# A change to a kernel

A Trainium2 kernel in raw Bass. Each change is traced through the code before it is run; then its result is given, and at the end why.

## The inputs

From the reference program:

~~~python
kernel_name = 'mk_conv_preact_d4_conv_nchw64_r2_9d4c15'
~~~

The reference program's inputs, by name, type and shape:

~~~text
x: float32 [2, 32, 64, 64]
L0_conv_conv_w: float32 [32, 32, 3, 3]
L0_conv_off_w: float32 [18, 32, 3, 3]
L0_conv_off_b: float32 [18]
L0_conv_mask_w: float32 [9, 32, 3, 3]
L0_conv_mask_b: float32 [9]
L0_conv_gamma: float32 [32]
L0_conv_beta: float32 [32]
L1_conv_weight: float32 [32, 32, 1, 1]
L1_conv_alpha_x: float32 []
L1_conv_alpha_w: float32 []
L2_conv_offset_w: float32 [18, 32, 3, 3]
L2_conv_offset_b: float32 [18]
L2_conv_deform_w: float32 [32, 32, 3, 3]
L2_conv_deform_b: float32 [32]
L3_conv_w1: float32 [32, 32]
L3_conv_b1: float32 [32]
L3_conv_w2: float32 [32, 32]
L3_conv_b2: float32 [32]
L3_conv_w3: float32 [32, 32]
L3_conv_b3: float32 [32]
~~~

## The kernel

This version passes the check below. Parts that the changes do not touch are left out, as marked.

~~~python
import concourse.bass as bass
from concourse import mybir
from contextlib import ExitStack
F32 = mybir.dt.float32
BF16 = mybir.dt.bfloat16
I32 = mybir.dt.int32
U32 = mybir.dt.uint32
ALU = mybir.AluOpType
ACT = mybir.ActivationFunctionType
AXIS_X = mybir.AxisListType.X
B, C, H, W = 2, 32, 64, 64
N = H * W
TAPS = 9
P = 128
TILES = N // P
GRID = H + 1
PITCH = W + 2
QPIX = -(-GRID * PITCH // P) * P
QTILES = QPIX // P
BLK = 512
NBLK = N // BLK
CORNERS = 4
# ... lines 23 to 30 left out
SLOTS = 4
# ... lines 32 to 38 left out
DENSE_TILES = 11
GATHERED = (TILES - DENSE_TILES, TILES)
FIRST_OF = (0, GATHERED[0])
STEPS = DENSE * TAPS
TILE_AT = {n: i for i, n in enumerate(n for n in range(1, STEPS - 1) if n not in (5, 7, 14, 21))}
PAIRS = TILES // 2
KEY_QUADS = TILES // 4
FIRST_MERGED = 4
MERGED = (PAIRS - FIRST_MERGED) // 2
MAXIMA = 32
# ... lines 49 to 52 left out
FIRST_FILLS = 16
FILLS_BESIDE = [[0, 1, 2], [3, 4, 5], [6, 7, 8], [9, 10], [11, 12], [13, 14], [15], []]
# ... lines 55 to 60 stand in the diff
    ctx = ExitStack()
    with ctx:
        def sb(name, shape, dt=F32):
            return ctx.enter_context(nc.sbuf_tensor(name, shape, dt))
        def sem(name):
            return ctx.enter_context(nc.semaphore(name))
# ... lines 67 to 72 left out
        x_of = [xs[C * b:C * b + C, :] for b in range(B)]
# ... lines 74 to 76 left out
        at = 2 * TAPS * CHUNK
# ... lines 78 to 90 left out
        scratch = sb("scratch", [P, 4096])
        work = sb("probs_and_weighted", [P, 4 * BLK + CORNERS * TAPS * C])
        keys = [work[:, KEY_QUADS * P * b:KEY_QUADS * P * (b + 1)] for b in range(B)]
        weighted = work[:, 4 * BLK:4 * BLK + CORNERS * TAPS * C]
        tile_data = sb("tile_data", [P, SLOTS * TAPS * CORNERS * C + B * TILES * TAPS * CORNERS])
        gathered = tile_data[:, 0:SLOTS * TAPS * CORNERS * C].rearrange("p (u n) -> p u n", u=SLOTS)
        corner_w = tile_data[:, SLOTS * TAPS * CORNERS * C:].rearrange("p (t k) -> p t k", t=B * TILES)
        q_rep = (y_all[:, 0:N], arena[:, 0:N])
# ... lines 99 to 105 stand in the diff
        conv_stats = sb("conv_stats", [B * C, NBLK, 6])
        row_w = tile_data[:, SLOTS * TAPS * CORNERS * C:]
        row_dist = tile_data[:, 0:B * TILES * TAPS * ROWS4].rearrange("p (n j) -> p n j", j=ROWS4)
        first_row = work[:, 0:TILES * TAPS].rearrange("p (t k) -> p t k", t=TILES)
        in_rows = work[:, TILES * TAPS:(B + 1) * TILES * TAPS]
        in_rows_off = work[:, (B + 1) * TILES * TAPS:(2 * B + 1) * TILES * TAPS]
# ... lines 112 to 121 left out
        ones = sb("ones", [P, P])
# ... lines 123 to 143 left out
        psum = ctx.enter_context(nc.psum_tensor("psum", [P, 8, BLK], F32))
# ... lines 145 to 155 left out
        pos, floor_i, floor_f, above = ([y_all[:, N * b + k * CO:N * b + (k + 1) * CO] for b in range(B)] for k in range(4))
        floor_i = [f.bitcast(I32) for f in floor_i]
# ... lines 158 to 163 stand in the diff
        band_int = band_int.bitcast(I32)
        chunk = 3 * BLK
        band_x, band_id = ([y_all[:, (2 * u + k) * chunk:(2 * u + k + 1) * chunk].rearrange("p (t n) -> p t n", t=3)
                            for u in range(2)] for k in range(2))
        conv_parts = scratch[0:3 * C, 2 * chunk:2 * chunk + BLK]
        band_sel = scratch[:, 0:2 * chunk].rearrange("p (u j n) -> p u j n", u=2, j=BAND_PAIRS)
        band_prod = work[:, 0:chunk].rearrange("p (m n) -> p m n", m=ROW_SETS)
# ... lines 171 to 175 left out
        f3 = [flat_quads[:, at:at + values].rearrange("p (t c) -> p t c", t=TILES)
              for at in (0, B * QPIX - values)]
        probs = flat_quads[:, values:values + 2 * 4 * BLK].rearrange("p (u n) -> p u n", u=2)
# ... lines 179 to 215 left out
        parts_added = sem("conv_parts_added"); dense_read = sem("dense_read")
        gathers = [sem(f"gathers_{u}") for u in range(SLOTS)]
        tile_steps = sem("tile_steps"); samples = sem("samples_ready"); turned = sem("samples_turned")
        vals_and_weights = sem("vals_and_weights_ready"); first_weights = sem("first_weights_taken"); outs = sem("outs_done"); outs_read = sem("outs_read")
# ... lines 220 to 223 left out
        g3_ready = sem("g3_ready"); filled = sem("bank_filled"); high_taken = sem("high_taken"); fill_read = sem("fill_read")
        weights_spread = sem("weights_spread"); rest_cols = sem("rest_columns"); q_ready = sem("q_ready")
# ... lines 226 to 232 stand in the diff
                            if (dy == 1 or sy == 0) and (dx == 1 or sx == 0)]) for sy in range(2) for sx in range(2)]
        N_CONST = 16 * (9 * DEFORMS + 11)
        NM_STEPS, SUM_STEPS = 5, 6
        def lin(n, scale=1, off=0):
            var, step, start = n
            if isinstance(var, int):
                return (var * step + start) * scale + off
            return var * (step * scale) + (start * scale + off)
        def wait(eng, semaphore, value):
            if not isinstance(value, int) or value > 0:
                eng.wait_ge(semaphore, value)
        NORM_0, NORM_BN, NORM_1, NORM_2, NORM_3 = 0, 1, 2, 3, 4
        BOTH = slice(0, B * C)
        IMAGE = [slice(C * b, C * b + C) for b in range(B)]
# ... lines 247 to 263 left out
        def fill_kind(n):
            if n < NBLK:
                return "k", n
            if n == NBLK or n > NBLK + 6:
                return "q", max(0, n - NBLK - 6)
# ... lines 269 to 275 stand in the diff
            return FILLS_BESIDE[t], range(c, c + SCORED_BESIDE[t])
        FILL_AT = [(NBLK - 2, d) for d in range(1, KEY_QUADS)] + [(NBLK - 1, d) for d in range(KEY_QUADS)]
        PARTS_BANK, ADDED_BANK, TURNED_BANK = 3, 4, 4
        def mix_bank(b, ky):
            return 3 * b + ky
        TURN_BANK = (6, 7)
# ... lines 282 to 301 left out
        def taken(b, fills):
            var, stp, start = fills
# ... lines 304 to 308 left out
        def fill_ahead(b, j):
            var, stp, start = j
            return (var, stp, start + FIRST_FILLS + FILLS * b)
        def before(b, j):
# ... lines 313 to 318 stand in the diff
            return MERGED_SCORED if tiles else SCORED
        @block.sync
        def _(sp):
            for h in range(2):
                for b in range(B):
                    here = slice(N // 2 * h, N // 2 * (h + 1))
                    sp.dma_start(x_of[b][:, here], x[b].rearrange("c h w -> c (h w)")[:, here]).then_inc(x_loaded[h], 16)
# ... lines 326 to 338 left out
            for b in range(B):
                sp.dma_start(col[IMAGE[b], 2:3], conv2_b).then_inc(consts_loaded, 16)
# ... lines 341 to 395 left out
            for b in range(B):
                sp.wait_ge(x_final, NBLK * (b + 1))
                sp.dma_start(out[b].rearrange("c h w -> c (h w)"), x_of[b]).then_inc(out_stored, 16)
            sp.wait_ge(out_stored, 16 * B)
        @block.gpsimd
        def _(pool):
            steps = [0]
            def const(ins, ready=None):
# ... lines 404 to 406 left out
                if ready is not None:
                    pool.sem_inc(ready, 1)
# ... lines 409 to 470 left out
            def far_table():
# ... lines 472 to 474 left out
                stored, part_of = 0, QPIX * CORNERS * C // P // 4
# ... lines 476 to 493 left out
            for d in range(DEFORMS):
# ... lines 495 to 512 left out
                for b in range(B):
# ... lines 514 to 518 left out
                    with pool.Fori(1 if b == 0 else 0, GATHERED[b] // SLOTS) as i:
                        for u in range(SLOTS):
                            slot = (FIRST_OF[b] + u) % SLOTS
                            await_samples((i, SLOTS, FIRST_OF[b] + u - SLOTS))
                            gather(quad_table[1][b], gathered[:, slot, :], slot, gathers[slot])
# ... lines 524 to 529 stand in the diff
            def step(ins):
                count[0] += 1
                ins.then_inc(dve, 1)
                v.wait_ge(dve, count[0])
            def normalise(n, rows, known, gammas=None):
                v.bn_aggr(mv[rows, n, 0:2], known).then_inc(var_ready, 1)
                v.wait_ge(dev_ready, n + 1)
                if gammas is None:
                    step(v.reciprocal(norm[rows, n, 0:1], mv[rows, n, 2:3]))
                    v.scalar_tensor_tensor(norm[rows, n, 1:2], mv[rows, n, 0:1], -1.0, norm[rows, n, 0:1],
                                           ALU.mult, ALU.mult).then_inc(norm_ready, 1)
                else:
# ... lines 542 to 545 left out
                    v.tensor_tensor(norm[rows, n, 1:2], norm[rows, n, 1:2], gammas[1], ALU.add).then_inc(norm_ready, 1)
# ... lines 547 to 574 left out
            def indices(b):
# ... lines 576 to 587 left out
                v.scalar_tensor_tensor(index_f[:, mine, :], ff[:, :, :, 0], float(PITCH), ff[:, :, :, 1],
                                       ALU.mult, ALU.add).then_inc(indexed, 1)
# ... lines 590 to 698 left out
            def far_pair(n):
# ... lines 700 to 705 left out
                for b in range(B):
                    v.wait_ge(rows_mixed, lin(n, 3, 3))
                    wait(v, halved[b] if b else l0_samples[b], lin(n))
                    at = lin(n, 1, TILES * b)
                    v.tensor_tensor(
# ... lines 711 to 713 left out
                        [:, :, :, None].to_broadcast([P, TAPS, CORNERS, C]), ALU.mult).then_inc(weighed[b], 3)
# ... lines 715 to 717 left out
            def l0_group_stats(g):
                var, stp, start = g
# ... lines 720 to 740 left out
            def corner_products(n, weights, corners_of):
                wait(v, samples, lin(n))
                v.tensor_tensor(
# ... lines 744 to 746 left out
                    [:, :, :, None].to_broadcast([P, TAPS, CORNERS, C]), ALU.mult).then_inc(tile_steps, 1)
            def corner_sums(n, u):
                v.wait_ge(tile_steps, lin(n, 2, 1))
                half = 2 * TAPS * C
# ... lines 751 to 753 left out
                wait(v, turned, lin(n, 1, -1))
                v.tensor_tensor(sampled[:, u, :], weighted[:, 0:half // 2], weighted[:, half // 2:half], ALU.add)\
                    .then_inc(samples, 1)
            def weight_corners(b, pair, u, copied=True):
                var, stp, start = pair
# ... lines 759 to 762 left out
                if copied:
                    wait(v, vals_and_weights, lin(tile_no(b, pair, u)))
# ... lines 765 to 768 left out
            def finish(b, pair, u):
                v.wait_ge(outs, lin(tile_no(b, pair, u), 1, 1))
                var, stp, start = pair
                at = lin((var, 2 * stp, 2 * start + u), P)
                here = slice(at, at + P) if isinstance(at, int) else bass.ds(at, P)
                v.scalar_tensor_tensor(x_of[b][:, here], psum[IMAGE[b], SAMPLES, 0:P], col[IMAGE[b], 2:3], x_of[b][:, here],
                                       ALU.add, ALU.add).then_inc(outs_read, 1)
            def finished_block_stats(b, j):
                var, stp, start = j
                v.wait_ge(outs_read, lin(j, 4, FIRST_OF[b] + 4))
# ... lines 779 to 781 left out
            def place_bands():
# ... lines 783 to 794 left out
                band_step(v.tensor_scalar(band_no, band_no, 0.5, 1.0 / SPAN, ALU.add, ALU.mult))
                band_step(v.tensor_copy(band_int, band_no))
                band_step(v.tensor_copy(over, band_int))
                band_step(v.tensor_tensor(band_no, over, band_no, ALU.is_gt))
# ... lines 799 to 805 stand in the diff
            def select_bands(n):
                v.wait_ge(band_hat_x, n + 1)
# ... lines 808 to 816 left out
            def weigh_bands(n, m):
# ... lines 818 to 822 left out
                v.tensor_tensor(band_prod[:, m, 0:w], psum[:, m, 0:w], hat_y[n % 2][:, m, 0:w], ALU.mult).then_inc(band_prods, 1)
            def finish_dense(i):
                v.wait_ge(parts_added, i + 1)
                j = NBLK - DENSE + i
                w = width(TAPS * i)
                here = slice(BLK * j + BLK - w, BLK * j + BLK)
                v.scalar_tensor_tensor(x_of[0][:, here], psum[0:C, ADDED_BANK, 0:w], col[0:C, 2:3], x_of[0][:, here],
                                       ALU.add, ALU.add).then_inc(dense_read, 1)
# ... lines 831 to 834 left out
                v.bn_stats(kept[:, 6 * j:6 * j + 6], x_of[0][:, here]).then_inc(finished_stat, 1)
            def dense_and_tiles():
                v.wait_ge(first_weights, 1)
                select_bands(0)
                before = None
                for n in range(STEPS):
# ... lines 841 to 855 left out
                    if before is not None:
# ... lines 857 to 859 left out
                        if before == GATHERED[0] - 1:
                            v.wait_ge(outs_read, GATHERED[0])
                            v.wait_ge(dense_read, 1)
                            j, kept = before // 4, stats[IMAGE[0], :, :].rearrange("p j k -> p (j k)")
                            v.bn_stats(kept[:, 6 * j:6 * j + 6], x_of[0][:, BLK * j:BLK * j + BLK]).then_inc(finished_stat, 1)
# ... lines 865 to 869 left out
                    before = tile
                finish_dense(DENSE - 1)
            def add_relu():
                for q in range(4):
                    here = slice(N // 4 * q, N // 4 * (q + 1))
                    v.wait_ge(bn_out, q + 1)
                    v.tensor_tensor(xs[:, here], xs[:, here], ys[:, here], ALU.add).then_inc(relu_added, 1)
# ... lines 877 to 892 left out
            def l1_sign_ste(b):
                v.wait_ge(l1_tanh, b + 1)
                step(v.tensor_tensor(l1_sign_q[:, b, :], l1_sign_q[:, b, :], l1_tanh_q[:, b, :], ALU.subtract))
                v.tensor_tensor(l1_sign_q[:, b, :], l1_sign_q[:, b, :], l1_tanh_q[:, b, :], ALU.add).then_inc(l1_signs, 1)
# ... lines 897 to 902 left out
            def l3_variance():
                v.wait_ge(finished_stat, NBLK)
                v.bn_aggr(mv[IMAGE[0], NORM_3, 0:2], stats[IMAGE[0], 0:NBLK, :]).then_inc(var_ready, 1)
            def l3_normed():
# ... lines 907 to 909 left out
                v.scalar_tensor_tensor(norm[rows, n, 1:2], mv[rows, n, 0:1], -1.0, norm[rows, n, 0:1],
                                       ALU.mult, ALU.mult).then_inc(norm_ready, 1)
# ... lines 912 to 915 left out
            def read_fill(b, n, block=None):
# ... lines 917 to 920 left out
                here = slice(lo, lo + BLK) if isinstance(lo, int) else bass.ds(lo, BLK)
                fills = n if isinstance(n, tuple) else (0, 0, n + FILLS * b)
                bank = psum[:, fill_bank(b, n), :]
                if kind in "qk":
# ... lines 925 to 929 left out
                    v.scalar_tensor_tensor(dst, dst, keep_rest[:, c:c + 1], bank, ALU.mult, ALU.add).then_inc(fill_read, 1)
# ... lines 931 to 940 left out
            def prepare_image_1(j, s):
# ... lines 942 to 946 left out
                if (j, s) == (NBLK - 2, 1):
# ... lines 948 to 950 left out
                    v.scalar_tensor_tensor(norm[rows, n, 1:2], mv[rows, n, 0:1], -1.0, norm[rows, n, 0:1],
                                           ALU.mult, ALU.mult).then_inc(norm_ready, 1)
# ... lines 953 to 957 left out
            def queries(b, j, off=0):
                var, stp, start = j
                return (var, stp, start + NBLK * b + off)
            def largest(b, j, chunks):
                for c in chunks:
                    v.wait_ge(chunk_scored, lin(queries(b, j), MAXIMA, c + 1))
                    v.reduce_max(maxes[:, c // NBLK, c % NBLK:c % NBLK + 1], psum[:, FREE + c % 2, :], AXIS_X)\
                        .then_inc(maxed, 1)
            def negated(b, j):
                q = queries(b, j)
                v.wait_ge(maxed, lin(q, MAXIMA, MAXIMA))
                wait(v, nm_mm, lin(q))
# ... lines 970 to 982 left out
            def sum_part(b, j, k):
                q = queries(b, j)
                total, inverse, quotient = att_sum[:, 0, :], att_sum[0:C, 1, :], att_sum[IMAGE[b], 2, :]
                if k == 0:
                    v.wait_ge(sums_copied, lin(q, 1, 1))
                    v.tensor_tensor(total, att_halves[:, 0, :], att_halves[:, 1, :], ALU.add).then_inc(sum_steps, 1)
                    v.wait_ge(sum_steps, lin(q, SUM_STEPS, 1))
                elif k <= 4:
                    part_of = slice(P * (k - 1), P * k)
                    v.reciprocal(inverse[:, part_of], att_sum[C:2 * C, 0, part_of]).then_inc(sum_steps, 1)
                elif k == 5:
                    v.wait_ge(sum_steps, lin(q, SUM_STEPS, 5))
                    v.tensor_tensor(quotient, total[0:C, :], inverse, ALU.mult).then_inc(sum_steps, 1)
                else:
                    v.wait_ge(sum_steps, lin(q, SUM_STEPS, 6))
# ... lines 998 to 1003 stand in the diff
                wait(v, scored, lin(queries(b, j), 2 * KEY_QUADS))
                at = lin(j, BLK)
                here = slice(at, at + BLK) if isinstance(at, int) else bass.ds(at, BLK)
# ... lines 1007 to 1012 stand in the diff
                if last and b == 0:
                    b_next, nxt = 1, (0, 0, 0)
                scored_at = scored_in(b, last, tiles)
                more = sum(scored_at) > 0
                for s in range(KEY_QUADS):
                    if prepare is not None:
                        prepare(s)
                    if tiles and s % 2 == 0 and s:
                        finish(1, *merged_pair(j, s // 2 - 1))
# ... lines 1022 to 1035 stand in the diff
                        finished_block_stats(1, (var, stp, start + FIRST_MERGED // 2))
            def attention(b):
                v.wait_ge(residuals, 1 + 4 * b)
                if b == 0:
                    assert MERGED == NBLK - 2
                    attend(b, (0, 0, 0), first=True, tiles=True, ahead=True)
                    with v.Fori(1, MERGED) as j:
# ... lines 1043 to 1047 left out
                else:
                    read_fill(1, FIRST_FILLS - 1)
                    attend(b, (0, 0, 0), ahead=True)
                    with v.Fori(1, NBLK - 2) as j:
# ... lines 1052 to 1059 stand in the diff
                    v.wait_ge(x_loaded[2 * j // NBLK], 16 * B)
                block_stats(j)
# ... lines 1062 to 1101 left out
            first = (0, 0, 0)
# ... lines 1103 to 1124 left out
        def _(act):
# ... lines 1126 to 1130 left out
            def take_sums():
                for k in range(NBLK):
                    j = 2 * (k % 4) + k // 4
                    act.wait_ge(block_stat, 2 * NBLK + k + 1)
                    act.activation(xs[:, BLK * j:BLK * j + BLK], psum[0:B * C, j, :], ACT.Identity).then_inc(l1_added, 1)
# ... lines 1136 to 1146 left out
            def copy_offsets(b, h):
                act.wait_ge(convs, 2 * b + h + 1)
                act.activation(flat_0[:, b, h, :], psum[:, 2 * b + h, :], ACT.Identity).then_inc(convs_copied, 1)
# ... lines 1150 to 1231 left out
            def hats_of_bands(x, y):
# ... lines 1233 to 1246 left out
                if x < STEPS:
                    act.wait_ge(band_dist_x, x + 1)
                    act.activation(across, across, ACT.Relu, scale=-1.0, bias=ones[:, 0:1]).then_inc(band_hat_x, 1)
                if 0 <= y < STEPS:
                    act.wait_ge(band_dist_y, y + 1)
                    down = hat_y[y % 2][:, :, 0:width(y)]
                    act.activation(down, down, ACT.Relu, scale=-1.0, bias=ones[:, 0:1]).then_inc(band_hat_y, 1)
            def copy_parts(i):
                act.wait_ge(band_convs, TAPS * (i + 1))
                w = width(TAPS * i)
                act.activation(conv_parts[:, 0:w], psum[0:3 * C, PARTS_BANK, 0:w], ACT.Identity).then_inc(parts_copied, 1)
            def dense_and_tiles():
# ... lines 1259 to 1264 left out
                for n in range(STEPS):
                    hats_of_bands(n + 2, n + 1)
                    if TILE_AT.get(n - 1) is not None:
                        before = TILE_AT[n - 1]
# ... lines 1269 to 1272 left out
            def l1_normed():
# ... lines 1274 to 1276 left out
                for q in range(2, 4):
                    act.activation(l1_normed_q[C * q:C * q + C, 1, :], x_of[1][:, N // 4 * q:N // 4 * (q + 1)], ACT.Identity,
                                   scale=norm[IMAGE[1], NORM_1, 0:1], bias=norm[IMAGE[1], NORM_1, 1:2]).then_inc(l1_g_rest, 1)
# ... lines 1280 to 1285 left out
            def take_fill(b, n, block=None):
# ... lines 1287 to 1292 left out
                here = slice(lo, lo + BLK) if isinstance(lo, int) else bass.ds(lo, BLK)
# ... lines 1294 to 1298 left out
                act.activation((qa if kind == "q" else ka)[b][:, here], bank, ACT.Identity).then_inc(high_taken, 1)
            def l3_residual():
                act.wait_ge(g3_ready, 1)
                act.activation(x_of[0], x_of[0], ACT.Identity, scale=one_more[IMAGE[0], :],
                               bias=norm[IMAGE[0], NORM_3, 1:2]).then_inc(residuals, 1)
            def prepare_image_1(j, s):
# ... lines 1305 to 1316 left out
                if j == NBLK - 1 and 3 <= s < 7:
                    quarter = slice(N // 4 * (s - 3), N // 4 * (s - 2))
                    act.wait_ge(g3_ready, 5)
                    act.activation(x_of[1][:, quarter], x_of[1][:, quarter], ACT.Identity, scale=one_more[rows, :],
                                   bias=norm[rows, n, 1:2]).then_inc(residuals, 1)
            def copy_sums(b, j):
                var, stp, start = j
# ... lines 1324 to 1346 stand in the diff
                    if prepare is not None:
                        prepare(s)
                    if tiles and s % 2 == 0:
                        tile(1, *merged_pair(j, s // 2))
            def attention(b):
                if b == 0:
                    act.preload_act_table(ACT.Exp)
                    attend(b, (0, 0, 0), first=True, tiles=True, ahead=True)
                    with act.Fori(1, MERGED) as j:
                        attend(b, (j, 1, 0), tiles=True, ahead=True)
                    for j in range(MERGED, NBLK):
                        attend(b, (0, 0, j), last=j == NBLK - 1, prepare=lambda s, j=j: prepare_image_1(j, s))
                else:
                    take_fill(1, FIRST_FILLS - 1)
                    attend(b, (0, 0, 0), ahead=True)
                    with act.Fori(1, NBLK - 2) as j:
# ... lines 1363 to 1370 stand in the diff
            mask(0)
            act.wait_ge(consts_made, 2)
# ... lines 1373 to 1385 left out
            for q in range(4):
                here = slice(N // 4 * q, N // 4 * (q + 1))
# ... lines 1388 to 1415 left out
        def _(pe):
# ... lines 1417 to 1469 left out
            def turn_0(n, b):
# ... lines 1471 to 1475 left out
                for g in range(3):
                    turned_to, part_of = psum[0:3 * C, TURN_BANK[b], P * g:P * g + P], slice(3 * C * g, 3 * C * g + 3 * C)
# ... lines 1478 to 1518 left out
            def rows(b):
                if b:
                    pe.wait_ge(bands_copied, BAND_PAIRS)
                for g in range(9):
                    wait(pe, rows_copied, 9 * b + g - 3)
# ... lines 1524 to 1527 left out
            def turn(b, pair, u):
                n = tile_no(b, pair, u)
                pe.wait_ge(samples, lin(n, 1, 1))
                wait(pe, outs_read, lin(n))
# ... lines 1532 to 1542 left out
            def turn_bands():
                by_corner = ident[:, :].rearrange("p (q c) -> p q c", q=CORNERS)
                pe.wait_ge(rows_copied, 9)
                for j in range(BAND_PAIRS):
                    for band in (2 * j, 2 * j + 1):
                        part_of = slice(W * (band % 2), W * (band % 2) + W)
# ... lines 1549 to 1574 left out
            def add_parts(i):
                pe.wait_ge(parts_copied, i + 1)
# ... lines 1577 to 1583 stand in the diff
                pe.wait_ge(conv_rep_loaded, 64)
                pe.wait_ge(stack_made, 1)
                before = None
                for n in range(STEPS):
# ... lines 1588 to 1598 left out
                    before = TILE_AT.get(n)
# ... lines 1600 to 1607 left out
            def l1_products(b, k):
# ... lines 1609 to 1613 left out
                for h in range(2):
                    here = slice(BLK * h, BLK * h + BLK)
# ... lines 1616 to 1621 left out
            def fill(b, n, block=None):
                kind, at = ("q", None) if block is not None else fill_kind(n)
                if block is None:
                    block = (0, 0, at)
                fills = n if isinstance(n, tuple) else (0, 0, n + FILLS * b)
                bank = fill_bank(b, n)
                if b or isinstance(n, tuple):
                    pe.wait_ge(fill_read, lin(fills))
                elif n >= 4:
                    pe.wait_ge(fill_read, n - 3)
                if kind in "qk":
                    lo = lin(block, BLK)
                    here = slice(lo, lo + BLK) if isinstance(lo, int) else bass.ds(lo, BLK)
                    last = pe.matmul(psum[:, bank, :], w_rep[:, 0 if kind == "q" else 1, :, :].rearrange("p r c -> p (r c)"),
                                     g2[0:C + 1, here], start=True, stop=True)
                elif kind in "pr":
                    c = C if kind == "p" else 2 * C
                    for r in range(4):
                        last = pe.matmul(psum[C * r:C * r + C, bank, :].rearrange("p (m n) -> p m n", m=4),
                                         w123_sb[:, c:c + C],
                                         g2[0:C + 1, :].rearrange("p (m r n) -> p m r n", r=4, n=P)[:, 4 * at:4 * at + 4, r, :],
                                         start=True, stop=True)
                else:
                    pe.wait_ge(fill_read, FILLS * b + n - 1)
                    for m in range(4):
                        last = pe.transpose(psum[:, bank, P * m:P * m + P], packed_values[:, 4 * at + m, :], ident[:, :])
                last.then_inc(filled, 1)
            def prepare_image_1(j, s):
                if (j, s) in FILL_AT:
                    n = FILL_AT.index((j, s))
                    if n == 0:
                        pe.wait_ge(outs_read, sum(GATHERED))
# ... lines 1654 to 1656 left out
            def score_chunks(b, j, chunks):
                var, stp, start = j
                n = (var, stp * MAXIMA, (start + NBLK * b) * MAXIMA)
                for c in chunks:
                    wait(pe, maxed, lin(n, 1, c - 1))
# ... lines 1662 to 1666 left out
            def turn_maxima(b, j):
                var, stp, start = j
                pe.wait_ge(nm_ready, lin((var, stp, start + NBLK * b), 1, 1))
                for t in range(4):
                    last = pe.matmul(psum[:, FREE, P * t:P * t + P], nm_parts[:, t, :, :].rearrange("p r k -> p (r k)"),
                                     ident_h[:, :], start=True, stop=True)
                last.then_inc(nm_mm, 1)
            def weigh(b, j, s, half):
# ... lines 1675 to 1680 stand in the diff
                                     probs[:, s % 2, BLK * i:BLK * i + BLK], start=s == 0 and half == 0,
# ... lines 1682 to 1689 stand in the diff
                    b_next, nxt = 1, (0, 0, 0)
                scored_at = scored_in(b, last, tiles)
                more = sum(scored_at) > 0
                c = 0
                for s in range(KEY_QUADS):
                    n = (var, KEY_QUADS * stp, KEY_QUADS * (start + NBLK * b) + s)
                    wait(pe, probs_ready, lin(n, 2))
                    if s == 0:
                        pe.wait_ge(q_ready, lin((var, stp, start + NBLK * b), 1, 1))
# ... lines 1699 to 1702 left out
                    if s == 0:
                        pe.wait_ge(nm_rows, lin((var, stp, start + NBLK * b), 1, 1))
# ... lines 1705 to 1710 left out
                    if m and c == 0:
                        if b_next != b:
                            pe.wait_ge(fill_read, FILLS + NBLK + 1)
                        else:
                            pe.wait_ge(fill_read, lin(j, 1, FILLS * b + FIRST_FILLS) if b or tiles else FILLS)
# ... lines 1716 to 1726 stand in the diff
                    for half in range(2):
                        if weighing:
                            weigh(*earlier, half)
                        score_chunks(b_next, nxt, range(cuts[1 + half], cuts[2 + half]))
                    c += m
                    if tiles and s % 2 == 0:
                        turn(1, *merged_pair(j, s // 2))
                    if tiles and s % 2 == 1:
# ... lines 1735 to 1742 stand in the diff
                if b == 0:
                    pe.wait_ge(fill_read, FIRST_FILLS)
                    attend(b, (0, 0, 0), first=True, tiles=True, ahead=True)
                    with pe.Fori(1, MERGED) as j:
                        attend(b, (j, 1, 0), tiles=True, ahead=True)
                    for j in range(MERGED, NBLK):
                        attend(b, (0, 0, j), last=j == NBLK - 1, prepare=lambda s, j=j: prepare_image_1(j, s))
                else:
                    pe.wait_ge(fill_read, FILLS + FIRST_FILLS - 1)
                    fill(1, FIRST_FILLS - 1)
                    attend(b, (0, 0, 0), ahead=True)
                    with pe.Fori(1, NBLK - 2) as j:
                        attend(b, (j, 1, 0), ahead=True)
                    attend(b, (0, 0, NBLK - 2))
# ... lines 1757 to 1762 stand in the diff
            offsets_0(1, 0)
            turn_offsets_0(0)
# ... lines 1765 to 1828 left out
~~~

## The check

Each version is built for the chip and then run in the instruction-level simulator with its race detector on. The run must end, and the outputs must be finite and agree with the reference within bounds. A version can fail by a data race, a semaphore race, a deadlock, NaN or inf, wrong values, a read of memory that it has not written, or a refusal by the build. The simulator fills memory that was never written with NaN and refuses most reads of bytes that still belong to an earlier tile.

## Change 1, to the kernel above

~~~diff
--- before.py
+++ after.py
@@ -55,6 +55,7 @@
 SCORED_BESIDE = [0, 0, 0, 4, 8, 8, 12, 0]
 FILLS = FIRST_FILLS + NBLK - 2
 SCORES, SUMS, FREE, SAMPLES = 0, 4, 5, 7
+TOTALS = SAMPLES
 HATS = 5
 def build(nc, x, off_w, off_b, conv_w, gamma, beta, l1_w, l1_ax, l1_aw, off2_w, off2_b, conv2_w, conv2_b,
           w123, b123, out):
@@ -99,7 +100,7 @@
         qa = (y_all[:, N:N + N // 2].bitcast(BF16), tile_data[:, 0:N // 2].bitcast(BF16))
         ka = (y_all[:, N + N // 2:2 * N].bitcast(BF16), arena[:, N:N + N // 2].bitcast(BF16))
         conv_rep = sb("conv_rep", [P, TAPS, C])
-        stack = sb("stack", [3 * C, C])
+        stack = sb("stack", [4 * C, C])
         band_cols = sb("band_columns", [P, BAND_PAIRS + ROW_SETS])
         reach = sb("reach", [P, B + 2])
         in_reach = sb("in_reach", [1, 1], U32)
@@ -158,6 +159,9 @@
         frac = [y_all[:, N * b + 3 * CO:N * b + 5 * CO].rearrange("p (n w) -> p n w", w=2) for b in range(B)]
         att_sum = scratch[0:2 * C, 0:3 * BLK].rearrange("p (s n) -> p s n", s=3)
         packed_values = scratch[:, 6 * BLK:8 * BLK].rearrange("p (m n) -> p m n", n=P)
+        att_groups = scratch[:, 4 * BLK:6 * BLK].rearrange("p (k n) -> p k n", k=2)
+        pair_sums = work[:, 4 * BLK:6 * BLK]
+        quad_sums = tile_data[:, N // 2:N // 2 + KEY_QUADS * BLK].rearrange("p (s n) -> p s n", s=KEY_QUADS)
         att_halves = scratch[0:2 * C, 4 * BLK:6 * BLK].rearrange("p (h n) -> p h n", h=2)
         band_pos, band_int, band_floor, band_no = (y_all[:, at:at + BLK] for at in (5 * CO, 5 * CO + BLK, N + 5 * CO, N + 5 * CO + BLK))
         band_frac = band_int
@@ -226,7 +230,7 @@
         chunk_scored = sem("chunk_scored"); maxed = sem("maxed"); nm_steps = sem("nm_steps")
         nm_ready = sem("nm_ready"); nm_mm = sem("nm_mm"); nm_rows = sem("nm_rows")
         scored = sem("scores_ready"); probs_ready = sem("probs_ready"); summed = sem("sums_done")
-        sums_copied = sem("sums_copied"); sum_steps = sem("sum_steps"); residuals = sem("residuals_added")
+        sums_copied = sem("sums_copied"); probs_paired = sem("probs_paired"); quads_summed = sem("quads_summed"); totals_made = sem("totals_made"); totals_copied = sem("totals_copied"); stacked = sem("stacked"); stacks_copied = sem("stacks_copied"); quotient_steps = sem("quotient_steps"); sum_steps = sem("sum_steps"); residuals = sem("residuals_added")
         x_final = sem("x_final")
         block = ctx.enter_context(nc.Block())
         SHIFTS = [(sy, sx, [(dy, dx) for dy in range(2) for dx in range(2)
@@ -269,7 +273,7 @@
             return "pprrvv"[n - NBLK - 1], (n - NBLK - 1) % 2
         def fill_bank(b, n):
             if isinstance(n, tuple):
-                return SAMPLES if b else FREE + 1
+                return FREE + 1
             return SAMPLES if b else SCORES + n % 4
         def beside_tile(t):
             c = sum(SCORED_BESIDE[:t])
@@ -313,6 +317,8 @@
             if b and isinstance(j[0], int) and j[2] == 0:
                 return 0, (0, 0, NBLK - 1)
             return b, (j[0], j[1], j[2] - 1)
+        def has_totals(b, j):
+            return b == 1 and not (isinstance(j[0], int) and j[2] == 0)
         def scored_in(b, last, tiles):
             if last:
                 return LAST_SCORED if b == 0 else NONE_SCORED
@@ -524,6 +530,22 @@
                     for n in range(FIRST_OF[b] + GATHERED[b] // SLOTS * SLOTS, FIRST_OF[b] + GATHERED[b]):
                         await_samples((0, 0, n - SLOTS))
                         gather(quad_table[1][b], gathered[:, n % SLOTS, :], n % SLOTS, gathers[n % SLOTS])
+            def sum_probs(j):
+                var, stp, start = j
+                for s in range(KEY_QUADS):
+                    p = (var, KEY_QUADS * stp, KEY_QUADS * start + s)
+                    pool.wait_ge(probs_ready, lin(p, 2, 2 * KEY_QUADS * NBLK + 2))
+                    wait(pool, quads_summed, lin(p))
+                    pool.tensor_tensor(pair_sums, probs[:, s % 2, 0:2 * BLK], probs[:, s % 2, 2 * BLK:4 * BLK], ALU.add)\
+                        .then_inc(probs_paired, 1)
+                    pool.wait_ge(probs_paired, lin(p, 1, 1))
+                    wait(pool, totals_made, lin(j, 2, 0 if s >= 4 else -1))
+                    pool.tensor_tensor(quad_sums[:, s, :], pair_sums[:, 0:BLK], pair_sums[:, BLK:2 * BLK], ALU.add)\
+                        .then_inc(quads_summed, 1)
+            pool.wait_ge(outs_read, sum(GATHERED))
+            sum_probs((0, 0, 0))
+            with pool.Fori(1, NBLK) as j:
+                sum_probs((j, 1, 0))
         @block.vector
         def _(v):
             count, block_count = [0], [0]
@@ -799,7 +821,7 @@
                 band_step(v.tensor_tensor(band_no, over, band_no, ALU.subtract))
                 v.scalar_tensor_tensor(band_frac, band_no, -float(SPAN), band_pos, ALU.mult, ALU.add)\
                     .then_inc(bands_made, 1)
-                for q in range(3):
+                for q in range(4):
                     mine = slice(C * q, C * q + C)
                     last = v.tensor_copy(stack[mine, :], ident[mine, mine])
                 last.then_inc(stack_made, 1)
@@ -998,6 +1020,21 @@
                     at = lin(j, BLK)
                     here = slice(at, at + BLK) if isinstance(at, int) else bass.ds(at, BLK)
                     v.tensor_tensor(x_of[b][:, here], x_of[b][:, here], quotient, ALU.add).then_inc(x_final, 1)
+            def quotient_part(b, j, k):
+                var, stp, start = j
+                total, inverse, quotient = att_sum[:, 0, :], att_sum[0:C, 1, :], att_sum[IMAGE[b], 2, :]
+                if k <= 4:
+                    v.wait_ge(stacks_copied, lin(j, 1, 1))
+                    part_of = slice(P * (k - 1), P * k)
+                    v.reciprocal(inverse[:, part_of], att_sum[C:2 * C, 0, part_of]).then_inc(quotient_steps, 1)
+                elif k == 5:
+                    v.wait_ge(quotient_steps, lin(j, 5, 4))
+                    v.tensor_tensor(quotient, total[0:C, :], inverse, ALU.mult).then_inc(quotient_steps, 1)
+                else:
+                    v.wait_ge(quotient_steps, lin(j, 5, 5))
+                    at = lin(j, BLK)
+                    here = slice(at, at + BLK) if isinstance(at, int) else bass.ds(at, BLK)
+                    v.tensor_tensor(x_of[b][:, here], x_of[b][:, here], quotient, ALU.add).then_inc(x_final, 1)
             def take_queries(b, j):
                 if isinstance(j[0], int) and j[2] == 0:
                     v.wait_ge(fill_read, FILLS * b + NBLK + 1)
@@ -1007,6 +1044,7 @@
                 v.tensor_copy(q_now, q_rep[b][:, here]).then_inc(q_ready, 1)
             def attend(b, j, first=False, last=False, tiles=False, prepare=None, ahead=False):
                 var, stp, start = j
+                totalled = has_totals(b, j)
                 nxt = (var, stp, start + 1)
                 c = 0
                 b_next = b
@@ -1022,14 +1060,16 @@
                     if tiles and s % 2 == 0:
                         weight_corners(1, *merged_pair(j, s // 2))
                         sum_corners(1, *merged_pair(j, s // 2))
+                    for k in {5: (1, 2), 6: (3, 4), 7: (5, 6)}.get(s, ()) if totalled else ():
+                        quotient_part(*before(b, j), k)
                     largest(b_next, nxt, range(c, c + scored_at[s]))
                     c += scored_at[s]
                     if s == KEY_QUADS - 1 and more:
                         take_queries(b_next, nxt)
                         negated(b_next, nxt)
-                    if s and not first:
+                    if s and not first and not totalled:
                         sum_part(*before(b, j), s - 1)
-                    if ahead and s == (3 if b else KEY_QUADS - 1):
+                    if ahead and s == KEY_QUADS - 1:
                         read_fill(b, fill_ahead(b, j), (var, stp, start + 2))
                     if tiles and s == KEY_QUADS - 1:
                         finish(1, *merged_pair(j, 3))
@@ -1052,8 +1092,8 @@
                         attend(b, (j, 1, 0), ahead=True)
                     attend(b, (0, 0, NBLK - 2))
                     attend(b, (0, 0, NBLK - 1), last=True)
-                    for k in range(7):
-                        sum_part(b, (0, 0, NBLK - 1), k)
+                    for k in range(1, 7):
+                        quotient_part(b, (0, 0, NBLK - 1), k)
                     v.wait_ge(x_final, NBLK * B)
             for j in range(NBLK):
                 if j % (NBLK // 2) == 0:
@@ -1324,23 +1364,39 @@
                 act.wait_ge(summed, lin((var, stp, start + NBLK * b), KEY_QUADS, KEY_QUADS))
                 act.activation(att_halves[:, 0, :], psum[0:2 * C, SUMS, :], ACT.Identity)
                 act.activation(att_halves[:, 1, :], psum[2 * C:4 * C, SUMS, :], ACT.Identity).then_inc(sums_copied, 1)
+            def copy_groups(j):
+                var, stp, start = j
+                act.wait_ge(sum_steps, SUM_STEPS * NBLK)
+                act.wait_ge(summed, lin((var, stp, start + NBLK), KEY_QUADS, KEY_QUADS))
+                act.activation(att_groups[:, 0, :], psum[:, SUMS, :], ACT.Identity).then_inc(sums_copied, 1)
+            def copy_totals(j):
+                act.wait_ge(totals_made, lin(j, 2, 2))
+                act.activation(att_groups[:, 1, :], psum[:, TOTALS, :], ACT.Identity).then_inc(totals_copied, 1)
+            def copy_stacks(j):
+                act.wait_ge(stacked, lin(j, 1, 1))
+                act.activation(att_sum[:, 0, :], psum[0:2 * C, TOTALS, :], ACT.Identity).then_inc(stacks_copied, 1)
             def maxima_row(b, j):
                 var, stp, start = j
                 act.wait_ge(nm_mm, lin((var, stp, start + NBLK * b), 1, 1))
                 act.activation(nm_row[:, :], psum[:, FREE, :], ACT.Identity).then_inc(nm_rows, 1)
             def attend(b, j, first=False, last=False, tiles=False, prepare=None, ahead=False):
                 var, stp, start = j
+                totalled = has_totals(b, j)
                 for s in range(KEY_QUADS):
                     n = (var, KEY_QUADS * stp, KEY_QUADS * (start + NBLK * b) + s)
                     wait(act, summed, lin(n, 1, -1))
+                    if b:
+                        wait(act, probs_paired, lin((var, KEY_QUADS * stp, KEY_QUADS * start + s), 1, -1))
                     for h in range(2):
                         act.wait_ge(scored, lin(n, 2, h + 1))
                         act.activation(probs[:, s % 2, 2 * BLK * h:2 * BLK * (h + 1)],
                                        psum[:, SCORES + 2 * h:SCORES + 2 * h + 2, :].rearrange("p a n -> p (a n)"),
                                        ACT.Exp).then_inc(probs_ready, 1)
-                    if s == 0 and not first:
+                    if s == 0 and not first and not totalled:
                         copy_sums(*before(b, j))
-                    if ahead and s == (2 if b else KEY_QUADS - 1):
+                    if totalled and s in (0, 2, 4):
+                        (copy_groups, copy_totals, copy_stacks)[s // 2](before(b, j)[1])
+                    if ahead and s == KEY_QUADS - 1:
                         take_fill(b, fill_ahead(b, j), (var, stp, start + 2))
                     if s == KEY_QUADS - 1 and sum(scored_in(b, last, tiles)) > 0:
                         maxima_row(*((1, (0, 0, 0)) if last else (b, (var, stp, start + 1))))
@@ -1363,8 +1419,10 @@
                         attend(b, (j, 1, 0), ahead=True)
                     for j in range(NBLK - 2, NBLK):
                         attend(b, (0, 0, j), last=j == NBLK - 1)
-                    act.wait_ge(sum_steps, SUM_STEPS * (NBLK * B - 2) + 1)
-                    copy_sums(b, (0, 0, NBLK - 1))
+                    copy_groups((0, 0, NBLK - 1))
+                    copy_totals((0, 0, NBLK - 1))
+                    act.wait_ge(quotient_steps, 5 * (NBLK - 1))
+                    copy_stacks((0, 0, NBLK - 1))
             other_quads(0, lambda: copy_offsets_0(0, 0))
             copy_offsets_0(0, 1)
             copy_offsets_0(1, 0)
@@ -1577,7 +1635,7 @@
                 if i:
                     pe.wait_ge(dense_read, i)
                 w = width(TAPS * i)
-                pe.matmul(psum[0:C, ADDED_BANK, 0:w], stack[:, :], conv_parts[:, 0:w], start=True, stop=True).then_inc(parts_added, 1)
+                pe.matmul(psum[0:C, ADDED_BANK, 0:w], stack[0:3 * C, :], conv_parts[:, 0:w], start=True, stop=True).then_inc(parts_added, 1)
             def dense_and_tiles():
                 pe.wait_ge(bands_copied, BAND_PAIRS)
                 pe.wait_ge(bands_cleared, 1)
@@ -1675,6 +1733,13 @@
                 var, stp, start = j
                 n = (var, KEY_QUADS * stp, KEY_QUADS * (start + NBLK * b) + s)
                 pe.wait_ge(probs_ready, lin(n, 2, half + 1))
+                if b:
+                    for i in range(4) if half else ():
+                        last = pe.matmul(psum[C * i:C * i + C, SUMS, :], f3[b][:, 4 * s + i, 0:C],
+                                         probs[:, s % 2, BLK * i:BLK * i + BLK], start=s == 0, stop=s == KEY_QUADS - 1)
+                    if half:
+                        last.then_inc(summed, 1)
+                    return
                 for h in range(2):
                     i = 2 * half + h
                     last = pe.matmul(psum[2 * C * h:2 * C * h + 2 * C, SUMS, :], f3[b][:, 4 * s + i, :],
@@ -1682,8 +1747,22 @@
                                      stop=s == KEY_QUADS - 1 and half == 1)
                 if half:
                     last.then_inc(summed, 1)
+            def add_totals(j, late):
+                pe.wait_ge(quads_summed, lin(j, KEY_QUADS, 8 if late else 4))
+                for g in range(4):
+                    last = pe.matmul(psum[C * g:C * g + C, TOTALS, :], ones[:, 0:C], quad_sums[:, 4 * late + g, :],
+                                     start=not late, stop=bool(late))
+                last.then_inc(totals_made, 1)
+            def stack_groups(j):
+                var, stp, start = j
+                pe.wait_ge(sums_copied, lin((var, stp, start + NBLK), 1, 1))
+                pe.wait_ge(totals_copied, lin(j, 1, 1))
+                for k in range(2):
+                    last = pe.matmul(psum[C * k:C * k + C, TOTALS, :], stack[:, :], att_groups[:, k, :], start=True, stop=True)
+                last.then_inc(stacked, 1)
             def attend(b, j, first=False, last=False, tiles=False, prepare=None, ahead=False):
                 var, stp, start = j
+                totalled = has_totals(b, j)
                 nxt = (var, stp, start + 1)
                 b_next = b
                 if last and b == 0:
@@ -1716,11 +1795,11 @@
                     earlier = (b, j, s - 1) if s else (*before(b, j), KEY_QUADS - 1)
                     weighing = s > 0 or not first
                     ready = min(m, 2)
-                    half_way = ready if tiles and s % 2 == 0 else max(ready, m // 2 + ready // 2)
+                    half_way = ready if b or tiles and s % 2 == 0 else max(ready, m // 2 + ready // 2)
                     cuts = [c, c + ready, c + half_way, c + m]
                     score_chunks(b_next, nxt, range(cuts[0], cuts[1]))
-                    if ahead and b == 0 and s == KEY_QUADS - 1:
-                        pe.wait_ge(maxed, lin((var, stp, start + 1), MAXIMA, MAXIMA))
+                    if ahead and s == KEY_QUADS - 1:
+                        pe.wait_ge(maxed, lin((var, stp, start + 1 + NBLK * b), MAXIMA, MAXIMA))
                         fill(b, fill_ahead(b, j), (var, stp, start + 2))
                     if s == 1:
                         wait(pe, sums_copied, lin((var, stp, start + NBLK * b)))
@@ -1735,8 +1814,14 @@
                         convolve(1, *merged_pair(j, s // 2))
                     if prepare is not None:
                         prepare(s)
-                    if ahead and b and s == 1:
-                        fill(b, fill_ahead(b, j), (var, stp, start + 2))
+                    if totalled and s == 1:
+                        add_totals(before(b, j)[1], 1)
+                    if totalled and s == 3:
+                        stack_groups(before(b, j)[1])
+                    if b and s == 5:
+                        if totalled:
+                            pe.wait_ge(stacks_copied, lin(j))
+                        add_totals(j, 0)
                     if s == KEY_QUADS - 1 and more:
                         turn_maxima(b_next, nxt)
             def attention(b):
@@ -1757,6 +1842,8 @@
                     attend(b, (0, 0, NBLK - 1), last=True)
                     for half in range(2):
                         weigh(b, (0, 0, NBLK - 1), KEY_QUADS - 1, half)
+                    add_totals((0, 0, NBLK - 1), 1)
+                    stack_groups((0, 0, NBLK - 1))
             first = (0, 0, 0)
             offsets_0(0, 0)
             offsets_0(0, 1)
~~~

### Trace

**Step 1, the hunks in order.**
- `TOTALS = SAMPLES`: PSUM bank 7 gets a second use.
- `stack` grows from 96 to 128 partitions.
- New views: `att_groups` (scratch 2048:3072), `pair_sums` (work 2048:3072), `quad_sums` (tile_data 2048:6144).
- Seven semaphores are added.
- `fill_bank`: tuple fills of image 1 move from bank 7 to bank 6.
- `has_totals` is true for image 1, blocks 1 to 7.
- GpSimd: `sum_probs`, 8 steps for each of 8 blocks.
- Vector: the stack copy gets a fourth quarter, `quotient_part` is added, and the image 1 fill read moves to s=7.
- Scalar: `copy_groups`, `copy_totals`, `copy_stacks`, a `probs_paired` wait, and the take of the fill at s=7.
- PE: `weigh` for image 1 uses four quadrants; `add_totals` and `stack_groups` are added; the fill moves to s=7.

**Step 2, sizes and aliases.** `work` has 4·512 + 1152 = 3200 columns. The two `keys` views end at 2048, so `pair_sums` overlaps only `weighted`. `tile_data` has 4608 + 2304 = 6912 columns. `qa[1]` takes 0:2048, so `quad_sums` overlaps old gather slots and `corner_w`. Can a tile of image 1 still be using them? GpSimd first does `pool.wait_ge(outs_read, sum(GATHERED))`, 21 + 32 = 53. Each `outs_read` follows `outs`, which follows the samples, so the last read of `weighted` and `corner_w` lies behind it. `att_groups` covers partitions 64:128, which `att_halves` did not. No printed view keeps live data there in image 1; `packed_values` starts at 3072. Lines 145 to 155 and 171 to 175 are left out.

**Step 3, GpSimd against the exps.** The wait is `lin(p, 2, 2 * KEY_QUADS * NBLK + 2)`. For j=0, s=0 that is 130, both halves of quad 64. For j=3, s=2 it is 52 + 130 = 182 = 2·(64+26)+2. For j=7, s=7 it is 256, the last. Scalar overwrites slot s%2 at p after `probs_paired` ≥ p−1, so pair p−2 is finished. `summed` ≥ n−1 covers PE. Both inputs and outputs are SBUF, which GpSimd may use.

**Step 4, `pair_sums` and `quad_sums`.** The pair write waits `quads_summed` ≥ p, so the previous reader is done, and the quad add waits `probs_paired` ≥ p+1. These are semaphore waits, so the cores' independence warned of by the Trainium skill's "GPSIMD Engine Reference" does no harm. Reuse of `quad_sums`: s<4 waits `totals_made` ≥ 2j−1, which is `add_totals(j-1, 0)`. s≥4 waits 2j, which is `add_totals(j-1, 1)`. At j=0 the values are −1 and 0 and are skipped.

**Step 5, totals in bank 7.** The early call at s=5 waits `quads_summed` ≥ 8j+4 and starts quadrants 0 to 3. The late call in block j+1, s=1, waits 8j+8 and accumulates. Does one start clear another group's bits? The skill's "PSUM — Partial Sum Buffer" gives the clear as bank × written quadrant, and each group owns one quadrant. Between early and late no other PE write reaches bank 7, because tuple fills now return `FREE + 1`. Stack products come at s=3, after `totals_copied`. The next early start waits `stacks_copied` ≥ j. In block 0 there is no such wait, and bank 7 last held `fill(1, FIRST_FILLS - 1)`. The wait at `if m and c == 0` asks for `fill_read` ≥ 0+22+16 = 38, which is that fill's count. It covers s=5 provided scoring starts by then; `SCORED` is left out, though 32 chunks must fit in eight steps.

**Step 6, arithmetic.** `weigh` adds values for tile 4s+i into quadrant i, with start at s=0 only. `stack` is four identities, so k=0 gives the value sum at partitions 0:32. k=1 gives the sum of four total groups at 32:64, each row equal because `ones[:, 0:C]` is the weight. Quadrant g holds quads g and g+4, so all eight are counted once. Each pair-then-quad add sums all four tiles of a quad. `inverse` reads `att_sum[C:2 * C, 0]`, the denominator.

**Step 7, copies.** Image 0 gives `sums_copied` 8, its last in image 1 block 0. `copy_groups(0)` gives 9, and `stack_groups(0)` waits 8+1 = 9. In block 1, PE at s=1 waits 9 before restarting bank 4. `copy_groups` also waits `sum_steps` ≥ 48, so `att_halves` and slot 0 of `att_sum` are finished with. Rewriting `att_groups` follows `stacked` of the previous block on Scalar's own queue.

**Step 8, `att_sum` slot 0.** Does `copy_stacks(j)` overwrite it while `quotient_part(j-1)` reads? Vector runs parts 5 and 6 before `take_queries` at s=7, and part 6 waits `quotient_steps` ≥ 5j for block j−1, so part 5 has completed. `q_ready` then gates PE's scores at s=0 of the next block, which gate Scalar. The tail has no such path, and `act.wait_ge(quotient_steps, 5 * (NBLK - 1))` = 35 supplies it. Reciprocals of block 0 count 1 to 4 against a wait of 4; block 7 waits 39, then 40. `x_final` ends at 16.

**Step 9, cycles.** PE s=1 late totals need GpSimd's last quad of the previous block, which needs only finished exps. PE s=3 needs Scalar's s=2 copy, which needs PE s=1. Vector s=5 needs Scalar s=4, which needs PE s=3. PE s=5 needs Scalar s=4. GpSimd's s=4 needs totals 2j, made at PE s=1. Each points backwards. At the tail the order is weigh, late totals, `copy_groups` and `copy_totals`, stack, `copy_stacks`, quotient, also acyclic.

**Step 10, the moved fill.** PE at s=7 scores `min(m, 2)` chunks, then waits `maxed` for all 32 of block j+1+8 before filling bank 6. If `SCORED[7]` were above 2, the rest would be issued only after that wait and the queue would hang. `SCORED` stands in lines left out, so this stays open; image 0 shows only that `MERGED_SCORED` suits the same wait. Otherwise chunk 31's bank is free, and Scalar and Vector take the fill at s=7 ahead of their next block. The next scoring waits `fill_read` ≥ j+38 for block j, which is the count of block j−1's fill, so both q data and bank 6 are ready. `turn_maxima` uses bank 5.

**Step 11, operands.** `stack[0:3 * C, :]` keeps the old K=96 product. The fourth copy reads `ident` 96:128 and is made before `stack_made`. All new outputs start at a quadrant and fill 512 fp32.

**Step 12, weighing.** No printed line shows a race, wrong count or bad value. The open risk is the hang of step 10, which depends on the unseen `SCORED`. The riskiest new access is GpSimd's read of `probs` beside Scalar's overwrite, closed by `wait(act, probs_paired, ...)`. The forecast is a pass.

Verdict before the run: it passes the check (chance of passing: 77 in 100).

### Result

The version passed the check. It also gave the right result on a Trainium2 chip.

## Why change 1 passed

A near version failed with a data race:

~~~text
RaceCondition: Single-core race (core 0)
WRITE(scratch) without proper synchronization with prior op READ(scratch) which is DVE instruction #1661, but this WRITE is only synchronized with DVE instructions through #1660.
Prior Instruction I-4293 : DVE Reciprocal wait:S[stacks_copied]>=7 out=[dt.float32@scratch_set+512:[[4096, 32], [1, 128]]] in=[dt.float32@scratch_set+131072:[[4096, 32], [1, 128]]]  update:S[quotient_steps]++1
Current Instruction I-5943 : ACT Activation wait:S[stacked]>=8 out=[dt.float32@scratch_set:[[4096, 64], [1, 512]]] in=[dt.float32@psum_set+3584:[[4096, 64], [1, 512]], 0, 1, 0] func=ActivationFunctionType.Identity  update:S[stacks_copied]++1
~~~

From that version to this one:

~~~diff
--- before.py
+++ after.py
@@ -1420,6 +1420,8 @@
                     for j in range(NBLK - 2, NBLK):
                         attend(b, (0, 0, j), last=j == NBLK - 1)
-                    for copy in (copy_groups, copy_totals, copy_stacks):
-                        copy((0, 0, NBLK - 1))
+                    copy_groups((0, 0, NBLK - 1))
+                    copy_totals((0, 0, NBLK - 1))
+                    act.wait_ge(quotient_steps, 5 * (NBLK - 1))
+                    copy_stacks((0, 0, NBLK - 1))
             other_quads(0, lambda: copy_offsets_0(0, 0))
             copy_offsets_0(0, 1)
~~~

The easiest place to break is the tail, where `copy_stacks` for block 7 rewrites `att_sum[:, 0, :]`. The Vector engine's block 6 reciprocals and product read that slot.

In earlier blocks, part 6 waits on `quotient_steps` before `take_queries` increments `q_ready`. PE's next scores need `q_ready`, and Scalar's next exps need those scores. Block 7 scores nothing further (likely: `NONE_SCORED` is not printed), so that chain ends.

The tail is closed by `act.wait_ge(quotient_steps, 5 * (NBLK - 1))`. It asks for 35: four reciprocals and one product for each of blocks 0 to 6.

The near version lacked only this wait. Its message names the pair. The Reciprocal waiting `stacks_copied>=7` is block 6, part 1: it reads 128 columns from partition 32 of scratch. The ACT Activation waiting `stacked>=8` writes 64 partitions by 512 columns from scratch offset 0, and is synchronized only through DVE #1660, one short of #1661.

The rule, that another engine's write needs proper synchronization with the prior read, comes from the message. The skill's architecture page also says engines synchronize only through semaphores.

The trace in hindsight. Step 8 decided it: it saw that the tail lacks the `q_ready` path and quoted the wait for 35. Step 9's "which needs only finished exps" is false: block j's last quad also waits `totals_made` of 2j, already met by PE at s=1. Step 11's "All new outputs start at a quadrant and fill 512 fp32" is false: each reciprocal writes 128 columns and `pair_sums` takes 1024. Step 10 left a hang open on the unprinted `SCORED`, and step 5 also leaned on it. The run ended, so that hang does not occur. Step 2 left unseen scratch views open; the pass shows no clash there in the simulator. Step 12 ranked the `probs` read riskiest, while the near version failed at `att_sum`.

To carry over. When a per-block buffer is reused and its write-after-read order comes indirectly through the next block's work, check the last block, where that work is absent, for a wait on the readers' own semaphore and recount its value.
